# A change to a kernel

A Trainium2 kernel in raw Bass. Each change is traced through the code before it is run; then its result is given, and at the end why.

## The inputs

From the reference program:

~~~python
kernel_name = 'mk_adj_resnorm_d2_adj_r2_6a0649'
~~~

The reference program's inputs, by name, type and shape:

~~~text
x: float32 [2048, 256]
adj: float32 [2048, 2048]
L1_gnn_W_sa: float32 [256, 256]
L1_gnn_a_sa: float32 [1, 512]
L1_gnn_W_gcnb: float32 [256, 256]
L1_gnn_b_gcnb: float32 [256]
L1_gnn_Wa: float32 [1, 512]
L1_gnn_ba: float32 [1]
L1_gnn_Wb: float32 [1, 512]
L1_gnn_bb: float32 [1]
~~~

## The kernel

This version passes the check below.

~~~python
import concourse.bass as bass
from concourse import mybir
from contextlib import ExitStack
P = 128
def two_layer_gnn(nc, x, adj, adj_t, w_cat, a_sa, bias_row, out):
    F32, F32R, I8 = mybir.dt.float32, mybir.dt.float32r, mybir.dt.int8
    ALU, ACT, AX = mybir.AluOpType, mybir.ActivationFunctionType, mybir.AxisListType
    N, D = x.shape
    NB = N // P
    NQ = 4
    QT = NB // NQ
    QC = QT * P
    HALF = N // 2
    KT = D // P
    HC = D + 4
    GC = D + 2
    WC = HC + GC
    LN_EPS, COUNT_EPS, SUM_EPS, SLOPE = 1e-5, 1e-24, 1e-5, 0.01
    ctx = ExitStack()
    with ctx:
        def sb(name, shape, dt, stack=None):
            return (stack or ctx).enter_context(nc.sbuf_tensor(name, shape, dt))
        def bank(name):
            return ctx.enter_context(nc.psum_tensor(name, [P, 512], F32))
        def sem(name):
            return ctx.enter_context(nc.semaphore(name))
        h_hi, h_lo = sb("h_hi", [P, NB, D], F32R), sb("h_lo", [P, NB, D], F32R)
        g_hi, g_lo = sb("g_hi", [P, NB, GC], F32R), sb("g_lo", [P, NB, GC], F32R)
        x1 = sb("x1", [P, NB, D], F32)
        right = sb("right", [P, N], F32)
        blk_hi, blk_lo = sb("blk_hi", [P, NB, P], F32R), sb("blk_lo", [P, NB, P], F32R)
        rows = sb("rows", [P, 2, N], F32)
        cols = sb("cols", [P, 2, N], F32)
        w_f = sb("w_f", [P, KT, WC], F32)
        w_hi, w_lo = sb("w_hi", [P, KT, WC], F32R), sb("w_lo", [P, KT, WC], F32R)
        vr = sb("vr", [P, KT], F32)
        vr_hi, vr_lo = sb("vr_hi", [P, KT, P], F32R), sb("vr_lo", [P, KT, P], F32R)
        xt_hi, xt_lo = sb("xt_hi", [P, KT, P], F32R), sb("xt_lo", [P, KT, P], F32R)
        brow = sb("brow", [P, GC], F32)
        brow_hi, brow_lo = sb("brow_hi", [P, GC], F32R), sb("brow_lo", [P, GC], F32R)
        first_row = sb("first_row", [P, P], F32R)
        ident = sb("ident", [P, P], F32)
        nodecols = sb("nodecols", [P, NB, 3], F32)
        left99, left01 = sb("left99", [P, NB], F32), sb("left01", [P, NB], F32)
        minus_half = sb("minus_half", [P, 1], F32)
        cnt = sb("cnt", [P, 1], F32)
        cnt_g = sb("cnt_g", [P, 1], F32)
        scale = sb("scale", [P, 1], F32)
        deg2 = sb("deg2", [P, 2], F32)
        deg = sb("deg", [P, 1], F32)
        rdeg = sb("rdeg", [P, 2], F32)
        stats, mv = sb("stats", [P, 6], F32), sb("mv", [P, 2], F32)
        var_g, rstd = sb("var_g", [P, 1], F32), sb("rstd", [P, 1], F32)
        y = sb("y", [P, D], F32)
        x1_now = sb("x1_now", [P, D], F32)
        one = ExitStack()
        a_bc = sb("a_bc", [P, 2 * D], F32)
        x_hi, x_lo = sb("x_hi", [P, NB, D], F32R, one), sb("x_lo", [P, NB, D], F32R, one)
        inc = sb("inc", [P, N], F32, one)
        sgn, pos = sb("sgn", [P, N], I8, one), sb("pos", [P, N], I8, one)
        one.close()
        ct_hi, ct_lo = sb("ct_hi", [P, NB, P], F32R), sb("ct_lo", [P, NB, P], F32R)
        e = sb("e", [P, 2, N], F32)
        right01 = sb("right01", [P, N], F32)
        rowsum4 = sb("rowsum4", [P, 2, NQ], F32)
        rowsum, rrow = sb("rowsum", [P, 1], F32), sb("rrow", [P, 1], F32)
        zl, tl, attn = sb("zl", [P, 2], F32), sb("tl", [P, 2], F32), sb("attn", [P, 2], F32)
        coef = sb("coef", [P, 1], F32)
        nb_part = sb("nb_part", [P, D], F32)
        z, th, sig = sb("z", [P, D], F32), sb("th", [P, D], F32), sb("sig", [P, D], F32)
        out_sb = sb("out_sb", [P, 2, D], F32)
        turned = [bank("turned0"), bank("turned1")]
        acc = [bank("acc0"), bank("acc1")]
        ps_x, ps_h, ps_g, ps_r = bank("ps_x"), bank("ps_h"), bank("ps_g"), bank("ps_r")
        rows_in = sem("rows_in")
        rows2_in = sem("rows2_in")
        cols_in = sem("cols_in")
        x_in = [sem(f"x_in{q}") for q in range(NQ)]
        w_in, a_in, b_in = sem("w_in"), sem("a_in"), sem("b_in")
        id0, id1, ones0, ones1 = sem("id0"), sem("id1"), sem("ones0"), sem("ones1")
        half_set, brow0 = sem("half_set"), sem("brow0")
        xhi_done, xlo_done = sem("xhi_done"), sem("xlo_done")
        sgn_done, cnt_done = sem("sgn_done"), sem("cnt_done")
        cntg_done, scale_done = sem("cntg_done"), sem("scale_done")
        inc_done = sem("inc_done")
        deg_done, rdeg_done = sem("deg_done"), sem("rdeg_done")
        turn_done = sem("turn_done")
        hi_done, lo_done = sem("hi_done"), sem("lo_done")
        acc_done, y_done = sem("acc_done"), sem("y_done")
        st_done, mv_done = sem("st_done"), sem("mv_done")
        varg_done, rstd_done = sem("varg_done"), sem("rstd_done")
        x1n_done, x1_kept = sem("x1n_done"), sem("x1_kept")
        xt_done, xthi_done, xtlo_done = sem("xt_done"), sem("xthi_done"), sem("xtlo_done")
        h_done, g_done, r_done = sem("h_done"), sem("g_done"), sem("r_done")
        hhi_done, hlo_done = sem("hhi_done"), sem("hlo_done")
        ghi_done, glo_done = sem("ghi_done"), sem("glo_done")
        right_done, nodecols_done = sem("right_done"), sem("nodecols_done")
        v_done, whi_done, wlo_done, vhi_done, vlo_done = (
            sem("v_done"), sem("whi_done"), sem("wlo_done"), sem("vhi_done"), sem("vlo_done"))
        bhi_done, blo_done = sem("bhi_done"), sem("blo_done")
        left_done, right01_done = sem("left_done"), sem("right01_done")
        arg_done, exp_done, mask_done = sem("arg_done"), sem("exp_done"), sem("mask_done")
        cthi_done, ctlo_done, ctq_used = sem("cthi_done"), sem("ctlo_done"), sem("ctq_used")
        ag_done, eh_done = sem("ag_done"), sem("eh_done")
        zl_done, tl_done, attn_done = sem("zl_done"), sem("tl_done"), sem("attn_done")
        rs_done, rse_done, rrow_done, coef_done = (
            sem("rs_done"), sem("rse_done"), sem("rrow_done"), sem("coef_done"))
        nbp_done, z_done, th_done, sig_done = sem("nbp_done"), sem("z_done"), sem("th_done"), sem("sig_done")
        y2_done, out_done, out_stored = sem("y2_done"), sem("out_done"), sem("out_stored")
        sp_waits, act_waits, pool_waits, dve_waits = sem("sp_waits"), sem("act_waits"), sem("pool_waits"), sem("dve_waits")
        block = ctx.enter_context(nc.Block())
        def once(eng, s, value):
            if not isinstance(value, int) or value > 0:
                eng.wait_ge(s, value)
        def steps(eng, step, first, last):
            lo, hi = 2, NB - 2
            def has(b):
                return {k: 0 <= b - k < NB for k in range(-2, 3)}
            for b in range(first, lo):
                step(b, b % 2, has(b))
            with eng.Fori(lo // 2, hi // 2) as t:
                for s in range(2):
                    step(2 * t + s, s, has(lo))
            for b in range(hi, last + 1):
                step(b, b % 2, has(b))
        def steps2(eng, step):
            step(0, 0, True, False)
            step(1, 1, False, False)
            with eng.Fori(1, NB // 2 - 1) as t:
                for s in range(2):
                    step(2 * t + s, s, False, False)
            step(NB - 2, 0, False, False)
            step(NB - 1, 1, False, True)
        def quarter(t, q):
            return t[:, q * QC:(q + 1) * QC]
        def tiles(t, q):
            return t[:, q * QT:(q + 1) * QT, :].rearrange("p t c -> p (t c)")
        @block.sync
        def _(sp):
            adj_b = adj.rearrange("(b p) n -> b p n", p=P)
            x_v = x.rearrange("(t p) d -> p t d", p=P)
            out_b = out.rearrange("(b p) d -> b p d", p=P)
            sp.dma_start(rows[:, 0, :], adj_b[0]).then_inc(rows_in, 16)
            for q in range(NQ):
                sp.dma_start(x1[:, q * QT:(q + 1) * QT, :], x_v[:, q * QT:(q + 1) * QT, :]).then_inc(x_in[q], 16)
            sp.wait_ge(rows_in, 16)
            sp.dma_start(rows[:, 1, :], adj_b[1]).then_inc(rows_in, 16)
            with sp.Fori(1, NB // 2) as t:
                for s in range(2):
                    b = 2 * t + s
                    sp.wait_ge(rows_in, 16 * b)
                    sp.sem_inc(sp_waits, 1)
                    sp.wait_ge(inc_done, 2 * (b - 2) + 2)
                    sp.sem_inc(sp_waits, 1)
                    sp.dma_start(rows[:, s, :], adj_b[b]).then_inc(rows_in, 16)
            for b in range(2):
                if b:
                    sp.wait_ge(cols_in, 16)
                    sp.wait_ge(rows2_in, 16)
                sp.dma_start(cols[:, b, :], adj_t[b]).then_inc(cols_in, 16)
                sp.wait_ge(inc_done, 2 * (NB - 2 + b) + 2)
                sp.dma_start(rows[:, b, :], adj_b[b]).then_inc(rows2_in, 16)
            def load(b, s):
                sp.wait_ge(rows2_in, 16 * b)
                sp.sem_inc(sp_waits, 1)
                sp.wait_ge(mask_done, NQ * (b - 2) + NQ)
                sp.sem_inc(sp_waits, 1)
                sp.dma_start(rows[:, s, :], adj_b[b]).then_inc(rows2_in, 16)
                sp.wait_ge(cols_in, 16 * b)
                sp.sem_inc(sp_waits, 1)
                sp.wait_ge(ctlo_done, NQ * (b - 2) + NQ)
                sp.sem_inc(sp_waits, 1)
                sp.dma_start(cols[:, s, :], adj_t[b]).then_inc(cols_in, 16)
            def store(b, s, first=False):
                if not first:
                    sp.wait_ge(out_stored, 16 * b)
                    sp.sem_inc(sp_waits, 1)
                sp.wait_ge(out_done, b + 1)
                sp.sem_inc(sp_waits, 1)
                sp.dma_start(out_b[b], out_sb[:, s, :]).then_inc(out_stored, 16)
            LAG = 4
            for b in range(2, LAG + 2):
                load(b, b % 2)
                if b >= LAG:
                    store(b - LAG, b % 2, first=b == LAG)
            with sp.Fori(LAG // 2 + 1, NB // 2) as t:
                for s in range(2):
                    load(2 * t + s, s)
                    store(2 * t + s - LAG, s)
            for b in range(NB - LAG, NB):
                store(b, b % 2)
            sp.wait_ge(out_stored, 16 * NB)
        @block.gpsimd
        def _(pool):
            pool.memset(ident[:, :], 0.0).then_inc(id0, 1)
            pool.memset(minus_half[:, :], -0.5).then_inc(half_set, 1)
            pool.memset(first_row[:, :].bitcast(F32), 0.0).then_inc(ones0, 1)
            pool.memset(brow[:, :], 0.0).then_inc(brow0, 1)
            pool.wait_ge(id0, 1)
            pool.affine_select(out=ident[:, :], in_=ident[:, :], compare_op=ALU.not_equal, fill=1.0, base=0,
                               pattern=[[-1, P]], channel_multiplier=1).then_inc(id1, 1)
            pool.wait_ge(ones0, 1)
            pool.memset(first_row[0:1, :].bitcast(F32), 1.0).then_inc(ones1, 1)
            pool.wait_ge(half_set, 1)
            def rsqrt_of_var(n, n_first):
                once(pool, rstd_done, n)
                pool.wait_ge(mv_done, n + 1)
                pool.sem_inc(pool_waits, 1)
                pool.tensor_scalar(var_g[:, :], mv[:, 1:2], LN_EPS, 1.0, ALU.add, ALU.mult).then_inc(varg_done, 1)
                pool.wait_ge(varg_done, n + 1)
                once(pool, x1n_done, n if n_first else NB)
                if not n_first:
                    once(pool, out_done, n - NB)
                pool.tensor_tensor(rstd[:, :], var_g[:, :], minus_half[:, :], ALU.pow).then_inc(rstd_done, 1)
            def step(b, s, has):
                if has[1]:
                    rsqrt_of_var(b - 1, True)
                if has[-2]:
                    once(pool, scale_done, b + 2)
                    pool.wait_ge(cnt_done, b + 3)
                    pool.sem_inc(pool_waits, 1)
                    pool.tensor_scalar(cnt_g[:, :], cnt[:, :], float(2 * N), COUNT_EPS, ALU.min, ALU.max).then_inc(cntg_done, 1)
                    pool.wait_ge(cntg_done, b + 3)
                    once(pool, inc_done, 2 * (b + 1) + 2 if not isinstance(b, int) or b > -2 else 0)
                    pool.tensor_tensor(scale[:, :], cnt_g[:, :], minus_half[:, :], ALU.pow).then_inc(scale_done, 1)
                if has[1]:
                    pool.wait_ge(x1n_done, b)
                    pool.sem_inc(pool_waits, 1)
                    pool.tensor_copy(x1[:, b - 1, :], x1_now[:, :]).then_inc(x1_kept, 1)
            steps(pool, step, -2, NB)
            def final(b):
                once(pool, y2_done, b)
                pool.wait_ge(th_done, b + 1)
                pool.sem_inc(pool_waits, 1)
                pool.tensor_scalar(sig[:, :], th[:, :], 0.5, 0.5, ALU.mult, ALU.add).then_inc(sig_done, 1)
                pool.wait_ge(sig_done, b + 1)
                once(pool, out_done, b)
                pool.sem_inc(pool_waits, 1)
                pool.tensor_tensor(y[:, :], x1[:, b, :], sig[:, :], ALU.add).then_inc(y2_done, 1)
                rsqrt_of_var(NB + b, False)
            final(0)
            with pool.Fori(1, NB) as b:
                final(b)
        @block.scalar
        def _(act):
            act.dma_start(w_f[:, :, :], w_cat.rearrange("(k p) c -> p k c", p=P)).then_inc(w_in, 16)
            act.dma_start(a_bc[:, :], a_sa.partition_broadcast(P)).then_inc(a_in, 16)
            act.wait_ge(brow0, 1)
            act.dma_start(brow[0:1, :], bias_row).then_inc(b_in, 16)
            def split_hi(n, q):
                act.wait_ge(turn_done, n + 1)
                nc.scalar.copy(tiles(blk_hi, q), turned[q % 2][:, :]).then_inc(hi_done, 1)
            def step(b, s, has):
                for q in range(NQ):
                    if has[-1]:
                        split_hi(NQ * (b + 1) + q, q)
                    if has[-2] and q == 0:
                        act.wait_ge(rows_in, 16 * (b + 3))
                        once(act, cnt_done, b + 2)
                        nc.scalar.activation(sgn[:, :], rows[:, s, :], ACT.Sign).then_inc(sgn_done, 1)
                    if has[-2] and q == 1:
                        act.wait_ge(sgn_done, b + 3)
                        once(act, inc_done, 2 * (b + 1) + 2)
                        once(act, cntg_done, b + 2)
                        nc.scalar.activation(pos[:, :], sgn[:, :], ACT.Relu, accum_out=cnt[:, :]).then_inc(cnt_done, 1)
                    if has[2] and q == 0:
                        act.wait_ge(xt_done, b - 1)
                        nc.scalar.copy(xt_hi[:, :, :].rearrange("p k c -> p (k c)"), ps_x[:, 0:D]).then_inc(xthi_done, 1)
                    if has[2] and q == 2:
                        act.wait_ge(h_done, b - 1)
                        act.sem_inc(act_waits, 1)
                        nc.scalar.copy(h_hi[:, b - 2, :], ps_h[:, 0:D]).then_inc(hhi_done, 1)
                    if has[2] and q == 3:
                        act.wait_ge(g_done, b - 1)
                        act.sem_inc(act_waits, 1)
                        nc.scalar.copy(g_hi[:, b - 2, :], ps_g[:, 0:GC]).then_inc(ghi_done, 1)
                        act.wait_ge(r_done, b - 1)
                        act.sem_inc(act_waits, 1)
                        nc.scalar.copy(right[:, bass.ts(b - 2, P)], ps_r[:, 0:P]).then_inc(right_done, 1)
                if isinstance(b, int) and b == -2:
                    for q in range(NQ):
                        act.wait_ge(x_in[q], 16)
                        nc.scalar.copy(x_hi[:, q * QT:(q + 1) * QT, :], x1[:, q * QT:(q + 1) * QT, :]).then_inc(xhi_done, 1)
            steps(act, step, -2, NB + 1)
            def exps(b, s, q):
                act.wait_ge(arg_done, NQ * b + q + 1)
                if q == 0:
                    act.wait_ge(left_done, 2)
                act.sem_inc(act_waits, 1)
                eq = quarter(e[:, s, :], q)
                nc.scalar.activation(eq, eq, ACT.Exp, bias=left01[:, bass.ds(b, 1)], scale=-1.0).then_inc(exp_done, 1)
            def cols_hi(b, s, q):
                if q == 0:
                    act.wait_ge(cols_in, 16 * (b + 1))
                once(act, ctq_used, NQ * (b - 1) + q + 1)
                nc.scalar.copy(tiles(ct_hi, q), quarter(cols[:, s, :], q)).then_inc(cthi_done, 1)
            def attn_parts(b):
                once(act, attn_done, b)
                act.wait_ge(zl_done, b + 1)
                nc.scalar.activation(tl[:, :], zl[:, :], ACT.Tanh, scale=0.5).then_inc(tl_done, 1)
                once(act, z_done, b)
                act.wait_ge(attn_done, b + 1)
                nc.scalar.activation(nb_part[:, :], acc[1][:, 0:D], ACT.Copy, scale=attn[:, 1:2]).then_inc(nbp_done, 1)
            def final(b):
                once(act, sig_done, b)
                act.wait_ge(z_done, b + 1)
                nc.scalar.activation(th[:, :], z[:, :], ACT.Tanh, scale=0.5).then_inc(th_done, 1)
            for q in range(NQ):
                cols_hi(0, 0, q)
                exps(0, 0, q)
            def step2(b, s, first, last):
                for q in range(NQ):
                    split_hi(NQ * NB + NQ * b + q, q)
                    if q == 0 and not first:
                        final(b - 1)
                    if not last:
                        exps(b + 1, 1 - s, q)
                for q in range(NQ):
                    if not last:
                        cols_hi(b + 1, 1 - s, q)
                    if q == 1:
                        attn_parts(b)
            steps2(act, step2)
            final(NB - 1)
        @block.vector
        def _(dve):
            def split_lo(n, q):
                dve.wait_ge(hi_done, n + 1)
                nc.vector.tensor_tensor(tiles(blk_lo, q), turned[q % 2][:, :], tiles(blk_hi, q).bitcast(F32),
                                        ALU.subtract).then_inc(lo_done, 1)
            def build_inc(b, s, half):
                if half == 0:
                    dve.wait_ge(scale_done, b + 1)
                if not isinstance(b, int) or b > 0:
                    dve.wait_ge(turn_done, NQ * (b - 1) + 2 * half + 2)
                    if half == 0:
                        dve.wait_ge(deg_done, b)
                c = slice(half * HALF, (half + 1) * HALF)
                nc.vector.scalar_tensor_tensor(out=inc[:, c], in0=pos[:, c], scalar=scale[:, :], in1=rows[:, s, c],
                                               op0=ALU.mult, op1=ALU.add, accum_out=deg2[:, half:half + 1]).then_inc(inc_done, 1)
            def layer_norm_stats(n):
                once(dve, varg_done, n)
                once(dve, mv_done, n)
                nc.vector.bn_stats(stats[:, :], y[:, :]).then_inc(st_done, 1)
                dve.wait_ge(st_done, n + 1)
                dve.sem_inc(dve_waits, 1)
                nc.vector.bn_aggr(mv[:, :], stats[:, :]).then_inc(mv_done, 1)
            def step(b, s, has):
                if has[1]:
                    once(dve, x1n_done, b - 1)
                    dve.wait_ge(rdeg_done, b)
                    dve.wait_ge(acc_done, b)
                    nc.vector.scalar_tensor_tensor(out=y[:, :], in0=acc[1 - s][:, 0:D], scalar=rdeg[:, 1 - s:2 - s],
                                                   in1=x1[:, b - 1, :], op0=ALU.mult, op1=ALU.add).then_inc(y_done, 1)
                if has[-1]:
                    build_inc(b + 1, 1 - s, 1)
                if has[1]:
                    dve.wait_ge(y_done, b)
                    layer_norm_stats(b - 1)
                if has[-1]:
                    split_lo(NQ * (b + 1), 0)
                    dve.wait_ge(inc_done, 2 * (b + 1) + 2)
                    once(dve, rdeg_done, b + 1)
                    nc.vector.tensor_tensor(deg[:, :], deg2[:, 0:1], deg2[:, 1:2], ALU.add).then_inc(deg_done, 1)
                if has[2]:
                    dve.wait_ge(xthi_done, b - 1)
                    nc.vector.tensor_tensor(xt_lo[:, :, :].rearrange("p k c -> p (k c)"), ps_x[:, 0:D],
                                            xt_hi[:, :, :].rearrange("p k c -> p (k c)").bitcast(F32),
                                            ALU.subtract).then_inc(xtlo_done, 1)
                if has[-1]:
                    once(dve, y_done, b)
                    dve.wait_ge(deg_done, b + 2)
                    nc.vector.reciprocal(rdeg[:, 1 - s:2 - s], deg[:, :]).then_inc(rdeg_done, 1)
                    split_lo(NQ * (b + 1) + 1, 1)
                if has[1]:
                    dve.wait_ge(rstd_done, b)
                    once(dve, xt_done, b - 1)
                    once(dve, x1_kept, b - 1)
                    nc.vector.tensor_scalar(x1_now[:, :], y[:, :], mv[:, 0:1], rstd[:, :], ALU.subtract,
                                            ALU.mult).then_inc(x1n_done, 1)
                if has[-1]:
                    split_lo(NQ * (b + 1) + 2, 2)
                if has[-2]:
                    build_inc(b + 2, s, 0)
                if has[2]:
                    dve.wait_ge(hhi_done, b - 1)
                    nc.vector.tensor_copy(nodecols[:, b - 2, :], ps_h[:, D:D + 3]).then_inc(nodecols_done, 1)
                    nc.vector.tensor_tensor(h_lo[:, b - 2, :], ps_h[:, 0:D], h_hi[:, b - 2, :].bitcast(F32),
                                            ALU.subtract).then_inc(hlo_done, 1)
                if has[-1]:
                    split_lo(NQ * (b + 1) + 3, 3)
                if has[2]:
                    dve.wait_ge(ghi_done, b - 1)
                    nc.vector.tensor_tensor(g_lo[:, b - 2, :], ps_g[:, 0:GC], g_hi[:, b - 2, :].bitcast(F32),
                                            ALU.subtract).then_inc(glo_done, 1)
                if isinstance(b, int) and b == -2:
                    for q in range(NQ):
                        dve.wait_ge(xhi_done, q + 1)
                        t = slice(q * QT, (q + 1) * QT)
                        nc.vector.tensor_tensor(x_lo[:, t, :], x1[:, t, :], x_hi[:, t, :].bitcast(F32),
                                                ALU.subtract).then_inc(xlo_done, 1)
                if isinstance(b, int) and b == 0:
                    dve.wait_ge(w_in, 16)
                    dve.wait_ge(a_in, 16)
                    for k in range(KT):
                        for i, to in enumerate((w_f[:, k, D:D + 1], vr[:, k:k + 1])):
                            n = 2 * k + i
                            if n:
                                dve.wait_ge(v_done, n)
                            nc.vector.scalar_tensor_tensor(out=products, in0=w_f[:, k, 0:D], scalar=1.0,
                                                           in1=a_bc[:, i * D:(i + 1) * D], op0=ALU.mult, op1=ALU.mult,
                                                           accum_out=to).then_inc(v_done, 1)
                    dve.wait_ge(v_done, 2 * KT)
                    nc.vector.tensor_copy(w_hi[:, :, :], w_f[:, :, :]).then_inc(whi_done, 1)
                    for k in range(KT):
                        nc.vector.tensor_copy(vr_hi[:, k, :], vr[:, k:k + 1].to_broadcast([P, P])).then_inc(vhi_done, 1)
                    dve.wait_ge(b_in, 16)
                    nc.vector.tensor_copy(brow_hi[:, :], brow[:, :]).then_inc(bhi_done, 1)
                    dve.wait_ge(whi_done, 1)
                    nc.vector.tensor_tensor(w_lo[:, :, :], w_f[:, :, :], w_hi[:, :, :].bitcast(F32),
                                            ALU.subtract).then_inc(wlo_done, 1)
                    dve.wait_ge(vhi_done, KT)
                    for k in range(KT):
                        nc.vector.tensor_tensor(vr_lo[:, k, :], vr[:, k:k + 1].to_broadcast([P, P]),
                                                vr_hi[:, k, :].bitcast(F32), ALU.subtract).then_inc(vlo_done, 1)
                    dve.wait_ge(bhi_done, 1)
                    nc.vector.tensor_tensor(brow_lo[:, :], brow[:, :], brow_hi[:, :].bitcast(F32),
                                            ALU.subtract).then_inc(blo_done, 1)
            products = h_lo[:, 0, :]
            steps(dve, step, -2, NB + 1)
            def arg(b, s, q):
                if not isinstance(b, int) or b > 1:
                    dve.wait_ge(turn_done, NQ * NB + NQ * (b - 2) + q + 1)
                nc.vector.scalar_tensor_tensor(out=quarter(e[:, s, :], q), in0=quarter(right, q),
                                               scalar=left99[:, bass.ds(b, 1)], in1=quarter(right01, q),
                                               op0=ALU.add, op1=ALU.max).then_inc(arg_done, 1)
            def mask(b, s, q):
                dve.wait_ge(exp_done, NQ * b + q + 1)
                if q == 0:
                    dve.wait_ge(rows2_in, 16 * (b + 1))
                    if not isinstance(b, int) or b > 1:
                        dve.wait_ge(rs_done, b - 1)
                eq = quarter(e[:, s, :], q)
                nc.vector.scalar_tensor_tensor(out=eq, in0=quarter(rows[:, s, :], q), scalar=0.0, in1=eq,
                                               op0=ALU.not_equal, op1=ALU.mult,
                                               accum_out=rowsum4[:, s, q:q + 1]).then_inc(mask_done, 1)
            def cols_lo(b, s, q):
                dve.wait_ge(cthi_done, NQ * b + q + 1)
                nc.vector.tensor_tensor(tiles(ct_lo, q), quarter(cols[:, s, :], q), tiles(ct_hi, q).bitcast(F32),
                                        ALU.subtract).then_inc(ctlo_done, 1)
            def logits(b):
                once(dve, tl_done, b)
                dve.wait_ge(ag_done, b + 1)
                nc.vector.tensor_tensor(zl[:, :], acc[1][:, D:D + 2], nodecols[:, b, 1:3], ALU.add).then_inc(zl_done, 1)
                dve.wait_ge(mask_done, NQ * b + NQ)
            def rowsums(b, s):
                once(dve, rse_done, b)
                nc.vector.reduce_sum(rowsum[:, :], rowsum4[:, s, :], axis=AX.X).then_inc(rs_done, 1)
            def coefficients(b):
                once(dve, coef_done, b)
                once(dve, nbp_done, b)
                dve.wait_ge(tl_done, b + 1)
                nc.vector.tensor_scalar(attn[:, :], tl[:, :], 0.5, 0.5, ALU.mult, ALU.add).then_inc(attn_done, 1)
                dve.wait_ge(rs_done, b + 1)
                nc.vector.tensor_scalar(rrow[:, :], rowsum[:, :], SUM_EPS, None, ALU.add).then_inc(rse_done, 1)
                dve.wait_ge(rse_done, b + 1)
                nc.vector.reciprocal(rrow[:, :], rrow[:, :]).then_inc(rrow_done, 1)
                dve.wait_ge(rrow_done, b + 1)
                dve.wait_ge(attn_done, b + 1)
                once(dve, z_done, b)
                nc.vector.tensor_tensor(coef[:, :], rrow[:, :], attn[:, 0:1], ALU.mult).then_inc(coef_done, 1)
            def combine(b):
                once(dve, th_done, b)
                dve.wait_ge(eh_done, b + 1)
                dve.wait_ge(nbp_done, b + 1)
                dve.wait_ge(coef_done, b + 1)
                nc.vector.scalar_tensor_tensor(out=z[:, :], in0=acc[0][:, 0:D], scalar=coef[:, :], in1=nb_part[:, :],
                                               op0=ALU.mult, op1=ALU.add).then_inc(z_done, 1)
            def stats2(b):
                dve.wait_ge(y2_done, b + 1)
                layer_norm_stats(NB + b)
            def finish(b, s):
                dve.wait_ge(rstd_done, NB + b + 1)
                if not isinstance(b, int) or b > 1:
                    dve.wait_ge(out_stored, 16 * (b - 1))
                nc.vector.tensor_scalar(out_sb[:, s, :], y[:, :], mv[:, 0:1], rstd[:, :], ALU.subtract,
                                        ALU.mult).then_inc(out_done, 1)
            dve.wait_ge(nodecols_done, NB)
            nc.vector.tensor_scalar(left99[:, :], nodecols[:, :, 0], 1.0 - SLOPE, None, ALU.mult).then_inc(left_done, 1)
            nc.vector.tensor_scalar(left01[:, :], nodecols[:, :, 0], -SLOPE, None, ALU.mult).then_inc(left_done, 1)
            dve.wait_ge(left_done, 2)
            for q in range(NQ):
                dve.wait_ge(right_done, QT * (q + 1))
                nc.vector.tensor_scalar(quarter(right01, q), quarter(right, q), SLOPE, None, ALU.mult).then_inc(right01_done, 1)
                cols_lo(0, 0, q)
                dve.wait_ge(right01_done, q + 1)
                arg(0, 0, q)
            for q in range(NQ):
                mask(0, 0, q)
            def step2(b, s, first, last):
                if not first:
                    combine(b - 1)
                for q in range(NQ):
                    split_lo(NQ * NB + NQ * b + q, q)
                    if not last:
                        arg(b + 1, 1 - s, q)
                    if q == 2 and not first:
                        stats2(b - 1)
                for q in range(NQ):
                    if q == 1:
                        logits(b)
                        rowsums(b, s)
                    if not last:
                        cols_lo(b + 1, 1 - s, q)
                    if q == 0 and not first:
                        finish(b - 1, 1 - s)
                    if q == 1:
                        coefficients(b)
                    if not last:
                        mask(b + 1, 1 - s, q)
            steps2(dve, step2)
            combine(NB - 1)
            stats2(NB - 1)
            finish(NB - 1, (NB - 1) % 2)
        @block.tensor
        def _(pe):
            def transpose_quarter(n, src, q):
                if not isinstance(n, int) or n >= 2:
                    pe.wait_ge(lo_done, n - 1)
                for t in range(QT):
                    last = nc.tensor.transpose(turned[q % 2][:, t * P:(t + 1) * P],
                                               src[:, (q * QT + t) * P:(q * QT + t + 1) * P], ident[:, :])
                last.then_inc(turn_done, 1)
            def three(dst, hi, lo, mv_hi, mv_lo, start, stop):
                nc.tensor.matmul(dst, hi, mv_hi, start=start, stop=False)
                nc.tensor.matmul(dst, hi, mv_lo, start=False, stop=False)
                return nc.tensor.matmul(dst, lo, mv_hi, start=False, stop=stop)
            def product_quarter(dst, a_hi, a_lo, m_hi, m_lo, q, last_stops=True):
                for t in range(q * QT, (q + 1) * QT):
                    last = three(dst, a_hi[:, t, :], a_lo[:, t, :], m_hi[:, t, :], m_lo[:, t, :],
                                 t == 0, last_stops and t == NB - 1)
                return last
            def project(dst, c0, c1):
                for k in range(KT):
                    last = three(dst, xt_hi[:, k, :], xt_lo[:, k, :], w_hi[:, k, c0:c1], w_lo[:, k, c0:c1],
                                 k == 0, k == KT - 1)
                return last
            pe.wait_ge(id1, 1)
            def step(b, s, has):
                for q in range(NQ):
                    if has[0]:
                        pe.wait_ge(lo_done, NQ * b + q + 1)
                        if isinstance(b, int) and b == 0:
                            pe.wait_ge(xlo_done, q + 1)
                        if q == 0 and (not isinstance(b, int) or b > 1):
                            pe.wait_ge(y_done, b - 1)
                        last = product_quarter(acc[s][:, 0:D], blk_hi, blk_lo, x_hi, x_lo, q)
                        if q == NQ - 1:
                            last.then_inc(acc_done, 1)
                    if has[-1]:
                        if q % 2 == 0:
                            pe.wait_ge(inc_done, 2 * (b + 1) + q // 2 + 1)
                        transpose_quarter(NQ * (b + 1) + q, inc, q)
                    if has[2] and q == 1:
                        pe.wait_ge(xtlo_done, b - 1)
                        if isinstance(b, int) and b == 2:
                            pe.wait_ge(wlo_done, 1)
                            pe.wait_ge(vlo_done, KT)
                            pe.wait_ge(blo_done, 1)
                        else:
                            pe.wait_ge(hlo_done, b - 2)
                        project(ps_h[:, 0:HC], 0, HC).then_inc(h_done, 1)
                    if has[2] and q == 2:
                        if not isinstance(b, int) or b > 2:
                            pe.wait_ge(glo_done, b - 2)
                        project(ps_g[:, 0:GC], HC, WC).then_inc(g_done, 1)
                    if has[2] and q == 3:
                        if not isinstance(b, int) or b > 2:
                            pe.wait_ge(right_done, b - 2)
                        for k in range(KT):
                            last = three(ps_r[:, 0:P], vr_hi[:, k, :], vr_lo[:, k, :], xt_hi[:, k, :], xt_lo[:, k, :],
                                         k == 0, k == KT - 1)
                        last.then_inc(r_done, 1)
                    if has[1] and q == 3:
                        pe.wait_ge(x1n_done, b)
                        if not isinstance(b, int) or b > 1:
                            pe.wait_ge(xtlo_done, b - 1)
                        for k in range(KT):
                            last = nc.tensor.transpose(ps_x[:, k * P:(k + 1) * P], x1_now[:, k * P:(k + 1) * P], ident[:, :])
                        last.then_inc(xt_done, 1)
            def pe_steps():
                def has(b):
                    return {k: 0 <= b - k < NB for k in range(-2, 3)}
                for b in range(-1, 4):
                    step(b, b % 2, has(b))
                with pe.Fori(2, NB // 2 - 1) as t:
                    for s in range(2):
                        step(2 * t + s, s, has(4))
                for b in range(NB - 2, NB + 2):
                    step(b, b % 2, has(b))
            pe_steps()
            pe.wait_ge(ones1, 1)
            def step2(b, s, first, last):
                for q in range(NQ):
                    pe.wait_ge(ctlo_done, NQ * b + q + 1)
                    if q == 0:
                        if first:
                            pe.wait_ge(glo_done, NB - 1)
                            pe.wait_ge(y_done, NB)
                        else:
                            pe.wait_ge(nbp_done, b)
                            pe.wait_ge(zl_done, b)
                    if q == NQ - 1 and first:
                        pe.wait_ge(glo_done, NB)
                    product_quarter(acc[1][:, 0:GC], ct_hi, ct_lo, g_hi, g_lo, q, last_stops=False).then_inc(ctq_used, 1)
                    if q == NQ - 1:
                        nc.tensor.matmul(acc[1][:, 0:GC], first_row[:, :], brow_hi[:, :], start=False, stop=False)
                        nc.tensor.matmul(acc[1][:, 0:GC], first_row[:, :], brow_lo[:, :], start=False,
                                         stop=True).then_inc(ag_done, 1)
                    pe.wait_ge(mask_done, NQ * b + q + 1)
                    transpose_quarter(NQ * NB + NQ * b + q, e[:, s, :], q)
                for q in range(NQ):
                    pe.wait_ge(lo_done, NQ * NB + NQ * b + q + 1)
                    if q == 0:
                        if first:
                            pe.wait_ge(hlo_done, NB)
                        else:
                            pe.wait_ge(z_done, b)
                    last_mm = product_quarter(acc[0][:, 0:D], blk_hi, blk_lo, h_hi, h_lo, q)
                last_mm.then_inc(eh_done, 1)
            steps2(pe, step2)
_OUT = (2048, 256)
def kernel(x, adj, L1_gnn_W_sa, L1_gnn_a_sa, L1_gnn_W_gcnb, L1_gnn_b_gcnb, L1_gnn_Wa, L1_gnn_ba, L1_gnn_Wb, L1_gnn_bb):
    import numpy as np
    import concourse.bacc as bacc
    from concourse import mybir as mb
    from concourse.bass_utils import run_bass_kernel_spmd
    x, adj = np.asarray(x), np.asarray(adj)
    w_sa, w_g = np.asarray(L1_gnn_W_sa), np.asarray(L1_gnn_W_gcnb)
    wa, wb = np.asarray(L1_gnn_Wa), np.asarray(L1_gnn_Wb)
    n, d = x.shape
    gap = np.zeros((d, 1), np.float32)
    adj_t = adj.reshape(n // 128, 128, n // 128, 128).transpose(0, 3, 2, 1).reshape(n // 128, 128, n)
    arrays = {
        "x": x,
        "adj": adj,
        "adj_t": adj_t,
        "w_cat": np.concatenate([w_sa, gap, wa[:, d:].T, wb[:, d:].T, gap, w_g, wa[:, :d].T, wb[:, :d].T], axis=1),
        "a_sa": np.asarray(L1_gnn_a_sa),
        "bias_row": np.concatenate([np.asarray(L1_gnn_b_gcnb), np.asarray(L1_gnn_ba), np.asarray(L1_gnn_bb)])[None],
    }
    arrays = {k: np.ascontiguousarray(v) for k, v in arrays.items()}
    nc = bacc.Bacc("TRN2", target_bir_lowering=False, num_devices=1)
    args = [nc.dram_tensor(k, v.shape, mb.dt.from_np(v.dtype), kind="ExternalInput").ap() for k, v in arrays.items()]
    args.append(nc.dram_tensor("out", _OUT, mb.dt.float32, kind="ExternalOutput").ap())
    two_layer_gnn(nc, *args)
    r = run_bass_kernel_spmd(nc, [arrays], core_ids=[0])
    return r.results[0]["out"]
~~~

## The check

Each version is built for the chip and then run in the instruction-level simulator with its race detector on. The run must end, and the outputs must be finite and agree with the reference within bounds. A version can fail by a data race, a semaphore race, a deadlock, NaN or inf, wrong values, a read of memory that it has not written, or a refusal by the build. The simulator fills memory that was never written with NaN and refuses most reads of bytes that still belong to an earlier tile.

## Change 1, to the kernel above

~~~diff
--- before.py
+++ after.py
@@ -33,8 +33,7 @@
         cols = sb("cols", [P, 2, N], F32)
         w_f = sb("w_f", [P, KT, WC], F32)
         w_hi, w_lo = sb("w_hi", [P, KT, WC], F32R), sb("w_lo", [P, KT, WC], F32R)
-        vr = sb("vr", [P, KT], F32)
-        vr_hi, vr_lo = sb("vr_hi", [P, KT, P], F32R), sb("vr_lo", [P, KT, P], F32R)
+        wide = sb("wide", [P, P], F32)
         xt_hi, xt_lo = sb("xt_hi", [P, KT, P], F32R), sb("xt_lo", [P, KT, P], F32R)
         brow = sb("brow", [P, GC], F32)
         brow_hi, brow_lo = sb("brow_hi", [P, GC], F32R), sb("brow_lo", [P, GC], F32R)
@@ -95,8 +94,7 @@
         hhi_done, hlo_done = sem("hhi_done"), sem("hlo_done")
         ghi_done, glo_done = sem("ghi_done"), sem("glo_done")
         right_done, nodecols_done = sem("right_done"), sem("nodecols_done")
-        v_done, whi_done, wlo_done, vhi_done, vlo_done = (
-            sem("v_done"), sem("whi_done"), sem("wlo_done"), sem("vhi_done"), sem("vlo_done"))
+        v_done, whi_done, wlo_done, wide_done = sem("v_done"), sem("whi_done"), sem("wlo_done"), sem("wide_done")
         bhi_done, blo_done = sem("bhi_done"), sem("blo_done")
         left_done, right01_done = sem("left_done"), sem("right01_done")
         arg_done, exp_done, mask_done = sem("arg_done"), sem("exp_done"), sem("mask_done")
@@ -252,6 +250,9 @@
                 nc.scalar.copy(tiles(blk_hi, q), turned[q % 2][:, :]).then_inc(hi_done, 1)
             def step(b, s, has):
                 for q in range(NQ):
+                    if has[2] and q == 0:
+                        act.wait_ge(xt_done, b - 1)
+                        nc.scalar.copy(xt_hi[:, :, :].rearrange("p k c -> p (k c)"), ps_x[:, 0:D]).then_inc(xthi_done, 1)
                     if has[-1]:
                         split_hi(NQ * (b + 1) + q, q)
                     if has[-2] and q == 0:
@@ -263,12 +264,10 @@
                         once(act, inc_done, 2 * (b + 1) + 2)
                         once(act, cntg_done, b + 2)
                         nc.scalar.activation(pos[:, :], sgn[:, :], ACT.Relu, accum_out=cnt[:, :]).then_inc(cnt_done, 1)
-                    if has[2] and q == 0:
-                        act.wait_ge(xt_done, b - 1)
-                        nc.scalar.copy(xt_hi[:, :, :].rearrange("p k c -> p (k c)"), ps_x[:, 0:D]).then_inc(xthi_done, 1)
                     if has[2] and q == 2:
                         act.wait_ge(h_done, b - 1)
-                        act.sem_inc(act_waits, 1)
+                        once(act, r_done, b - 2)
+                        nc.scalar.copy(wide[:, :], ps_h[:, D + 3:D + 4].to_broadcast([P, P])).then_inc(wide_done, 1)
                         nc.scalar.copy(h_hi[:, b - 2, :], ps_h[:, 0:D]).then_inc(hhi_done, 1)
                     if has[2] and q == 3:
                         act.wait_ge(g_done, b - 1)
@@ -310,16 +309,17 @@
                 exps(0, 0, q)
             def step2(b, s, first, last):
                 for q in range(NQ):
+                    if q > 0 and not last:
+                        exps(b + 1, 1 - s, q - 1)
                     split_hi(NQ * NB + NQ * b + q, q)
                     if q == 0 and not first:
                         final(b - 1)
-                    if not last:
-                        exps(b + 1, 1 - s, q)
-                for q in range(NQ):
-                    if not last:
+                if not last:
+                    for q in range(NQ):
                         cols_hi(b + 1, 1 - s, q)
-                    if q == 1:
-                        attn_parts(b)
+                        if q == 0:
+                            exps(b + 1, 1 - s, NQ - 1)
+                attn_parts(b)
             steps2(act, step2)
             final(NB - 1)
         @block.vector
@@ -352,21 +352,21 @@
                     dve.wait_ge(acc_done, b)
                     nc.vector.scalar_tensor_tensor(out=y[:, :], in0=acc[1 - s][:, 0:D], scalar=rdeg[:, 1 - s:2 - s],
                                                    in1=x1[:, b - 1, :], op0=ALU.mult, op1=ALU.add).then_inc(y_done, 1)
-                if has[-1]:
-                    build_inc(b + 1, 1 - s, 1)
+                if has[2]:
+                    dve.wait_ge(xthi_done, b - 1)
+                    nc.vector.tensor_tensor(xt_lo[:, :, :].rearrange("p k c -> p (k c)"), ps_x[:, 0:D],
+                                            xt_hi[:, :, :].rearrange("p k c -> p (k c)").bitcast(F32),
+                                            ALU.subtract).then_inc(xtlo_done, 1)
                 if has[1]:
                     dve.wait_ge(y_done, b)
                     layer_norm_stats(b - 1)
+                if has[-1]:
+                    build_inc(b + 1, 1 - s, 1)
                 if has[-1]:
                     split_lo(NQ * (b + 1), 0)
                     dve.wait_ge(inc_done, 2 * (b + 1) + 2)
                     once(dve, rdeg_done, b + 1)
                     nc.vector.tensor_tensor(deg[:, :], deg2[:, 0:1], deg2[:, 1:2], ALU.add).then_inc(deg_done, 1)
-                if has[2]:
-                    dve.wait_ge(xthi_done, b - 1)
-                    nc.vector.tensor_tensor(xt_lo[:, :, :].rearrange("p k c -> p (k c)"), ps_x[:, 0:D],
-                                            xt_hi[:, :, :].rearrange("p k c -> p (k c)").bitcast(F32),
-                                            ALU.subtract).then_inc(xtlo_done, 1)
                 if has[-1]:
                     once(dve, y_done, b)
                     dve.wait_ge(deg_done, b + 2)
@@ -403,7 +403,7 @@
                     dve.wait_ge(w_in, 16)
                     dve.wait_ge(a_in, 16)
                     for k in range(KT):
-                        for i, to in enumerate((w_f[:, k, D:D + 1], vr[:, k:k + 1])):
+                        for i, to in enumerate((w_f[:, k, D:D + 1], w_f[:, k, D + 3:D + 4])):
                             n = 2 * k + i
                             if n:
                                 dve.wait_ge(v_done, n)
@@ -412,17 +412,11 @@
                                                            accum_out=to).then_inc(v_done, 1)
                     dve.wait_ge(v_done, 2 * KT)
                     nc.vector.tensor_copy(w_hi[:, :, :], w_f[:, :, :]).then_inc(whi_done, 1)
-                    for k in range(KT):
-                        nc.vector.tensor_copy(vr_hi[:, k, :], vr[:, k:k + 1].to_broadcast([P, P])).then_inc(vhi_done, 1)
                     dve.wait_ge(b_in, 16)
                     nc.vector.tensor_copy(brow_hi[:, :], brow[:, :]).then_inc(bhi_done, 1)
                     dve.wait_ge(whi_done, 1)
                     nc.vector.tensor_tensor(w_lo[:, :, :], w_f[:, :, :], w_hi[:, :, :].bitcast(F32),
                                             ALU.subtract).then_inc(wlo_done, 1)
-                    dve.wait_ge(vhi_done, KT)
-                    for k in range(KT):
-                        nc.vector.tensor_tensor(vr_lo[:, k, :], vr[:, k:k + 1].to_broadcast([P, P]),
-                                                vr_hi[:, k, :].bitcast(F32), ALU.subtract).then_inc(vlo_done, 1)
                     dve.wait_ge(bhi_done, 1)
                     nc.vector.tensor_tensor(brow_lo[:, :], brow[:, :], brow_hi[:, :].bitcast(F32),
                                             ALU.subtract).then_inc(blo_done, 1)
@@ -498,26 +492,27 @@
             for q in range(NQ):
                 mask(0, 0, q)
             def step2(b, s, first, last):
-                if not first:
-                    combine(b - 1)
                 for q in range(NQ):
-                    split_lo(NQ * NB + NQ * b + q, q)
                     if not last:
                         arg(b + 1, 1 - s, q)
+                    if q == 0 and not first:
+                        combine(b - 1)
+                    split_lo(NQ * NB + NQ * b + q, q)
                     if q == 2 and not first:
                         stats2(b - 1)
-                for q in range(NQ):
-                    if q == 1:
-                        logits(b)
-                        rowsums(b, s)
-                    if not last:
+                if not last:
+                    mask(b + 1, 1 - s, 0)
+                    for q in range(NQ):
                         cols_lo(b + 1, 1 - s, q)
-                    if q == 0 and not first:
-                        finish(b - 1, 1 - s)
-                    if q == 1:
-                        coefficients(b)
-                    if not last:
-                        mask(b + 1, 1 - s, q)
+                        if q == 0 and not first:
+                            finish(b - 1, 1 - s)
+                        if q < NQ - 1:
+                            mask(b + 1, 1 - s, q + 1)
+                elif not first:
+                    finish(b - 1, 1 - s)
+                logits(b)
+                rowsums(b, s)
+                coefficients(b)
             steps2(dve, step2)
             combine(NB - 1)
             stats2(NB - 1)
@@ -565,10 +560,10 @@
                         pe.wait_ge(xtlo_done, b - 1)
                         if isinstance(b, int) and b == 2:
                             pe.wait_ge(wlo_done, 1)
-                            pe.wait_ge(vlo_done, KT)
                             pe.wait_ge(blo_done, 1)
                         else:
                             pe.wait_ge(hlo_done, b - 2)
+                            pe.wait_ge(wide_done, b - 2)
                         project(ps_h[:, 0:HC], 0, HC).then_inc(h_done, 1)
                     if has[2] and q == 2:
                         if not isinstance(b, int) or b > 2:
@@ -577,10 +572,8 @@
                     if has[2] and q == 3:
                         if not isinstance(b, int) or b > 2:
                             pe.wait_ge(right_done, b - 2)
-                        for k in range(KT):
-                            last = three(ps_r[:, 0:P], vr_hi[:, k, :], vr_lo[:, k, :], xt_hi[:, k, :], xt_lo[:, k, :],
-                                         k == 0, k == KT - 1)
-                        last.then_inc(r_done, 1)
+                        pe.wait_ge(wide_done, b - 1)
+                        nc.tensor.transpose(ps_r[:, 0:P], wide[:, :], ident[:, :]).then_inc(r_done, 1)
                     if has[1] and q == 3:
                         pe.wait_ge(x1n_done, b)
                         if not isinstance(b, int) or b > 1:
~~~

### Trace

1. The hunks, in order.
- Allocation: `vr`, `vr_hi`, `vr_lo` go; `wide` [128,128] F32 is added.
- Semaphores: `vhi_done`, `vlo_done` go; `wide_done` is added.
- ACT layer-1 `step`: the `xt_hi` copy from `ps_x` moves to the head of q==0.
- ACT q==2: `sem_inc(act_waits)` becomes `once(act, r_done, b - 2)`; a new copy reads `ps_h[:, D+3]` broadcast into `wide`.
- ACT `step2`: `exps` lag one quarter; `exps(.., 3)` follows `cols_hi(.., 0)`; `attn_parts` goes last.
- DVE layer-1 `step`: `xt_lo` moves up; `build_inc(b+1, .., 1)` moves below the statistics.
- DVE b==0: the second accumulator lands in `w_f[:, k, D+3]`; the `vr` splits go.
- DVE `step2`: `arg`, `combine`, `mask`, `cols_lo`, `finish`, `logits` are reordered.
- PE: `vlo_done` wait removed; `wide_done >= b-2` added before `project(ps_h)`; the `ps_r` matmuls become one transpose of `wide`.

2. Values. `w_cat` has `gap` at columns 256 and 259, so D+3 = 259 lies inside HC = 260. The accumulator is written after `w_in >= 16` and before `v_done >= 4`, ahead of the `w_hi` copy. `ps_h[p, 259]` is the right score of node p; `wide[p, j]` = r[p]; the transpose gives `ps_r[j, p]` = r[p], the old layout. `nodecols` still reads columns 256:259. The operands are an fp32 PSUM read on ACT and an fp32 SBUF-to-PSUM transpose, both engine-legal. Space shrinks.

3. `wide`. ACT step b writes it after `h_done >= b-1` and `r_done >= b-2`. At b=2 nothing has read it; at b=3 `r_done >= 1` is the transpose of step 2; at b=17 `r_done >= 15`. PE reads after `wide_done >= b-1`. Both directions are closed. `ps_r` is still overwritten only after `right_done >= b-2`.

4. `ps_h` readers. DVE reads after `hhi_done >= b-1`. The `wide` copy precedes the `h_hi` copy on ACT, whose queue is strict FIFO per the Trainium skill, "PSUM — Partial Sum Buffer", so ACT and DVE do not meet in the bank. The next `project` waits `hlo_done` and `wide_done >= b-2`.

5. `xt_hi`/`xt_lo` reuse. The removed matmuls were readers. ACT step b writes `xt_hi` after `xt_done >= b-1`, raised at PE step b-1 q==3, after that step's `project` matmuls, which complete in program order. DVE writes `xt_lo` after `xthi_done >= b-1`, later still. `ps_x` is rewritten after `xtlo_done >= b-1`. Closed.

6. Do the early waits form a cycle? ACT head of step b needs PE step b-1 q==3, which needs `wide_done >= b-2` (ACT step b-1) and `x1n_done >= b-1` (DVE step b-1). That `x1n` comes after `split_lo(4b+1)` and needs `rstd_done >= b-1`, from pool step b-1, which needs `mv_done` from DVE step b-1. All come from earlier steps. In DVE step b, `build_inc(b+1, .., 1)` waits `turn_done >= 4b+4`, from PE step b-1. PE step b q==2 waits `inc_done >= 2b+4` from this instruction, which stands before any DVE wait on that PE work. ACT q==2 waits `h_done` from PE q==1, needing `xtlo_done >= b-1`, now early. No cycle.

7. `build_inc` neighbours. It writes `deg2[:, 1]`, read by the previous step's `deg` add; `deg_done >= b+1` was awaited on DVE in step b-1. The `rows` slot is reloaded only after `inc_done`.

8. Layer 2, `arg` ahead of `split_lo`. `arg(b+1, 1-s, q)` overwrites `e[:, 1-s]` quarter q after `turn_done >= 64 + 4(b-1) + q + 1`, the transpose of block b-1. At b=0, `arg(1, 1, q)` has no wait and slot 1 has no earlier user under that name; `arg(0, 0, q)` and the masks precede it on DVE. The earlier mask writer of that quarter is ordered through `mask_done` and `turn_done`.

9. `combine(b-1)` after `arg(b+1, .., 0)`: it waits `eh_done >= b`, `nbp_done >= b`, `coef_done >= b`, `th_done >= b-1`, all from step b-1. PE's second loop waits `z_done >= b` before writing `acc[0]`.

10. Cycle test, step2 b. ACT order: hi0, final(b-1), exp0, hi1, exp1, hi2, exp2, hi3, colhi0, exp3, colhi1..3, attn. exp q needs `arg` q; `arg` 1 follows `split_lo` 0, which needs hi0. `stats2(b-1)` needs pool's `y2_done >= b`, needing `th` from `final(b-1)`, needing `combine`. `arg` 3 follows `stats2`; exp3 is after hi3, and hi3 needs transpose 3, needing `lo_done` of quarter 1 only. PE's first loop needs `ctlo_done`, `mask_done`, `nbp_done >= b`, `zl_done >= b`, all produced in step b-1. `cols_hi(b+1, q)` waits `ctq_used >= 4b+q+1`, PE's first loop. DVE: mask0, colslo0, finish, mask1, colslo1, mask2, colslo2, mask3, colslo3; each waits on ACT work not dependent on later DVE work. `logits` then feeds `attn_parts`, which waits `attn_done` from `coefficients`. No cycle.

11. SP. `load(b+1)` waits `mask_done >= 4b` and `ctlo_done >= 4b`, from DVE step b-2. `finish(b-1)` waits `out_stored >= 16(b-2)`, store b-3, issued after `load(b+1)`; that store needs `out_done >= b-2`. At b=15 the `elif` branch runs `finish(14, 0)`, waiting `out_stored >= 208`, store 12. Counts are unchanged: 16 finishes, 64 masks.

12. `rowsum4`. `rowsums(b, s)` now runs after `mask(b+1, 1-s, *)`, the other slot. `mask(b+1, .., 0)` waits `rs_done >= b`, the read of block b-1 in the same slot. `logits` waits `mask_done >= 4b+4` before the sum.

13. `acc[1]` bank. DVE `logits` reads, then ACT reads after `zl_done >= b+1`; PE rewrites after `nbp_done` and `zl_done`. `ct_hi` quarter q is rewritten after `ctq_used`, which follows `ctlo_done`; `ct_lo` after `cthi_done`. `blk_hi` quarter q is rewritten after transpose (b, q), which PE issues after the second loop of b-1.

14. `y`, `mv`, `rstd`: `stats2(b-1)` still precedes `finish(b-1)`; pool writes `y` after `out_done >= b` and `rstd` after `out_done >= n-16`.

15. Semaphore steps. `exp_done` and `mask_done` still rise in q order on one engine each, so each wait value names one producer. The dropped `sem_inc` separated waits; now `h_done` and `r_done` waits stand together before one instruction, as two waits do in `attn_parts`; the Trainium skill does not say how the builder lowers this.

16. Weighing. No unordered access or wait cycle was found. The riskiest new access is the `wide` copy from `ps_h[:, D+3]`, closed by `act.wait_ge(h_done, b - 1)`, `once(act, r_done, b - 2)` and `pe.wait_ge(wide_done, b - 2)`. The version is forecast to pass.

Verdict before the run: it passes the check (chance of passing: 80 in 100).

### Result

The version passed the check.

## Why change 1 passed

A near version failed with a data race:

~~~text
PsumBankConflict: PSUM bank conflict (core 0): DVE READ(ps_h) and the earlier Activation READ(ps_h) both use PSUM bank 5, partitions 0-31, and nothing orders them: the earlier instruction is Activation instruction #35 and engine DVE is only synchronized with Activation instructions through #34.
Prior Instruction I-579 : ACT TensorCopy wait:S[r_done]>=R[Activation_tmp_570] out=[dt.float32@wide_set:[[128, 128], [1, 128]]] in=[dt.float32@ps_h_set+259:[[512, 128], [0, 128]]]  update:S[wide_done]++1
Current Instruction I-1194 : DVE TensorCopy out=[dt.float32@nodecols_set:R[DVE_tmp_1201][[48, 128], [1, 3]]] in=[dt.float32@ps_h_set+256:[[512, 128], [1, 3]]]  update:S[nodecols_done]++1
~~~

From that version to this one:

~~~diff
--- before.py
+++ after.py
@@ -267,8 +267,7 @@
                     if has[2] and q == 2:
                         act.wait_ge(h_done, b - 1)
-                        act.sem_inc(act_waits, 1)
-                        nc.scalar.copy(h_hi[:, b - 2, :], ps_h[:, 0:D]).then_inc(hhi_done, 1)
                         once(act, r_done, b - 2)
                         nc.scalar.copy(wide[:, :], ps_h[:, D + 3:D + 4].to_broadcast([P, P])).then_inc(wide_done, 1)
+                        nc.scalar.copy(h_hi[:, b - 2, :], ps_h[:, 0:D]).then_inc(hhi_done, 1)
                     if has[2] and q == 3:
                         act.wait_ge(g_done, b - 1)
~~~

The change gives `ps_h` a second ScalarE reader, the `wide` copy of column 259. VectorE's `nodecols` copy (columns 256:259) and `h_lo` subtract are gated by one line, `dve.wait_ge(hhi_done, b - 1)`, and VectorE has no wait on `wide_done`. So the wait on `hhi_done` must cover ScalarE's last read of that bank. Here the `wide` copy is issued first and the `h_hi` copy carrying `.then_inc(hhi_done, 1)` second, so the wait covers both. In the original kernel the `h_hi` copy was ScalarE's only read of `ps_h`.

The near version put the `h_hi` copy first. VectorE was then synchronized only through Activation #34, likely the `h_hi` copy, while #35 (I-579, the `wide` copy reading `ps_h_set+259`) was unordered against I-1194 (the `nodecols` copy reading `ps_h_set+256`), both in bank 5, partitions 0-31.

The rule comes from the Trainium skill, "PSUM — Partial Sum Buffer", and the message agrees with it: two engines in one bank and quadrant collide, even when both read and the columns are disjoint. That an increment on a later ScalarE compute instruction covers earlier ScalarE compute instructions is how the message counts. The page states a strict FIFO queue for ScalarE, and no chip run of this version is shown.

The trace in hindsight. Step 10's "each waits on ACT work" does not hold for `finish`, which waits on `rstd_done` from the pool and `out_stored` from the stores; step 11 covers the latter. Step 15's dropped `sem_inc` stood between the `h_done` wait and the `h_hi` copy, not between two waits. Step 4 decided it: "The `wide` copy precedes the `h_hi` copy on ACT", with VectorE reading after `hhi_done >= b-1`. That step took FIFO queue order as completion order, which the checker accepts. Step 16 named the right access but listed only the `h_done`, `r_done` and `wide_done` waits, all of which the failing near version also had. The result settles step 15's doubt: the adjacent `h_done` and `r_done` waits build and simulate. Step 8's "under that name" skipped the bytes freed by `one.close()`; `dve.wait_ge(acc_done, b)` at b=16 likely covers them, and the run reported nothing there.

To carry over. When a change adds a read of a PSUM bank on one engine, check that the waits another engine makes before touching that bank cover the first engine's last access to it. Reads against reads and disjoint columns count as conflicts.
